# A change to a kernel

A Trainium2 kernel in raw Bass. Each change is traced through the code before it is run; then its result is given, and at the end why.

## The inputs

From the reference program:

~~~python
kernel_name = 'mk_lm_tower_d1_tok_ids1024_r4_fa41df'
~~~

The reference program's inputs, by name, type and shape:

~~~text
x: int32 [16, 256]
L0_tok_emb: float32 [8000, 256]
L0_tok_w_q: float32 [256, 256]
L0_tok_w_k: float32 [256, 256]
L0_tok_w_v: float32 [256, 256]
L0_tok_pos_enc: float32 [512, 256]
L0_attn_ln_w: float32 [256]
L0_attn_ln_b: float32 [256]
L0_attn_in_proj_w: float32 [1288, 256]
L0_attn_conv_w: float32 [768, 4]
L0_attn_conv_b: float32 [768]
L0_attn_dt_bias: float32 [8]
L0_attn_A_log: float32 [8]
L0_attn_D: float32 [8]
L0_attn_norm_w: float32 [512]
L0_attn_out_proj_w: float32 [256, 512]
L0_ffn_w_router: float32 [256, 8]
L0_ffn_w1: float32 [8, 256, 1024]
L0_ffn_w2: float32 [8, 1024, 256]
L0_ffn_bias: float32 [1, 1, 256]
~~~

## The kernel

This version passes the check below. Parts that the changes do not touch are left out, as marked.

~~~python
import concourse.bass as bass
from concourse import mybir
from contextlib import ExitStack
F32 = mybir.dt.float32
F32R = mybir.dt.float32r
BF16 = mybir.dt.bfloat16
I32 = mybir.dt.int32
U32 = mybir.dt.uint32
ALU = mybir.AluOpType
ACT = mybir.ActivationFunctionType
AX = mybir.AxisListType
P = 128
EPS = 1e-5
LOG_TERMS = [2 * c for c in (0.1401222997817208, 0.13999570405708373, 0.20010849539480854, 0.333332065661304)]
class Turn:
    def __init__(self, reg, shift=0):
        self.reg, self.shift = reg, shift
    def value(self, factor, rest):
        return self.reg * factor + (self.shift * factor + rest)
# ... lines 20 to 24 left out
    def now(self, r, p, step=None):
        step = self.steps if step is None else step
        return r.value(2 * self.steps, self.credit - 2 * self.steps + p * self.steps + step)
# ... lines 28 to 35 left out
    def now(self, r, p):
        return r.value(self.per_turn, self.credit)
# ... lines 38 to 40 left out
class Chain:
# ... lines 42 to 44 left out
    def mark(self, ins):
        self.count += 1
        ins.then_inc(self.sem, 1)
        return self.count
    def wait(self, count=None):
# ... lines 50 to 69 left out
def lm_block(nc, tokens, emb, w_qT, w_kT, w_v, pos_encT, ln_w, ln_b, in_wT, conv_w, conv_b, dt_bias, A_log,
# ... lines 71 to 74 left out
    KD = DM // P
    L = 2 * P
    NB = T // L
    PAIRS = NB // 2
    DI = out_wT.shape[0]
# ... lines 80 to 86 left out
    NE = w_router.shape[2]
# ... lines 88 to 94 left out
    ROW = slots_dram.shape[1]
    C_W0, C_E0, C_TOK = DM, DM + 2, DM + 3
    assert (L, KD, MC, NS, TAPS) == (256, 2, 6, 128, 4) and NH * P == 1024 and NE == 8 and HD * NH == 4 * P
    FRONT_LINKS, BACK_LINKS, RESIDUAL_LINKS, ROUTING_LINKS, MOE_LINKS, N_EARLY, N_SMALL = 29, 4, 4, 14, 4, 2, 10
    with ExitStack() as ctx:
# ... lines 100 to 103 left out
        def signal(name, steps=1, credit=0):
            return Signal(sem(name), steps, credit)
# ... lines 106 to 118 left out
        first = ExitStack()
        fb = lambda name, shape, dt=F32: sb(name, shape, dt, first)
# ... lines 121 to 173 left out
        across = pair("across", [P, P])
        skip_diag = fb("skip_diag", [P, KI, P])
        xdec = pair("xdec", [P, DI])
        h2 = pair("h2", [P, KD, DM])
        hb = pair("hb", [P, KD, DM])
        rows = pair("rows", [P, KD, ROW])
        v2T = pair("v2T", [P, KD, L])
        nmax = pair("nmax", [P, KD]); rsum = pair("rsum", [P, KD]); rinv = pair("rinv", [P, KD])
        stats = pair("stats", [P, KD, 6]); mv = pair("mv", [P, KD, 2])
        lnv = pair("lnv", [P, 2, KD]); lnr = pair("lnr", [P, 2, KD]); lnm = pair("lnm", [P, KD])
        hu_s = pair("hu_s", [P, KD]); shift = pair("shift", [P, 2, KD])
# ... lines 185 to 198 left out
        first.close()
# ... lines 200 to 218 left out
        bank = [[ctx.enter_context(nc.psum_tensor(f"bank{p}{i}", [P, 512], F32)) for i in range(4)]
# ... lines 220 to 235 left out
        s_diag = sem("s_diag")
        s_wqk = sem("s_wqk")
        s_template = sem("s_template")
        s_fill = sem("s_fill")
        s_dump = sem("s_dump")
        idx_ready = signal("idx_ready", 1, 2)
        gathered = dma_signal("gathered", 16 * KD, 16 * KD)
        xT_psum = signal("xT_psum"); xT_ready = signal("xT_ready")
        tT_psum = signal("tT_psum"); v_psum = signal("v_psum"); tT_ready = signal("tT_ready")
# ... lines 245 to 251 stand in the diff
        dty_ready = signal("dty_ready"); dtn_ready = signal("dtn_ready"); dtw_ready = signal("dtw_ready"); a_ready = signal("a_ready")
        seg_in = signal("seg_in", 2)
        z_psum = signal("z_psum", 2); sz_ready = signal("sz_ready", 2)
        btg_psum = signal("btg_psum"); bs_ready = signal("bs_ready"); gm_ready = signal("gm_ready")
        xs_psum = signal("xs_psum", 2); xs_ready = signal("xs_ready", 2); xdt_ready = signal("xdt_ready", 2)
        seg_psum = signal("seg_psum", 4); decay_ready = signal("decay_ready", 4)
        edec_ready = signal("edec_ready"); xdec_ready = signal("xdec_ready")
        m_ready = [signal(f"m{c}_ready") for c in range(KD)]; skip_ready = signal("skip_ready", 2)
        yd_psum = signal("yd_psum", 2); yo_psum = signal("yo_psum")
        y_ready = signal("y_ready", 2); ss_ready = signal("ss_ready")
        yT_psum = signal("yT_psum", 2); yT_ready = signal("yT_ready", 2)
        msq_ready = signal("msq_ready"); rms_ready = signal("rms_ready")
        out_psum = signal("out_psum"); h2_ready = signal("h2_ready", 1, 2)
        lv2_ready = signal("lv2_ready"); lr2_ready = signal("lr2_ready")
        nm2_ready = signal("nm2_ready"); v2_ready = signal("v2_ready"); hb_ready = signal("hb_ready")
        hb_stored = dma_signal("hb_stored", 16, 16)
        v2T_psum = signal("v2T_psum"); v2T_ready = signal("v2T_ready")
        logit_psum = signal("logit_psum"); lg_ready = signal("lg_ready"); le_ready = signal("le_ready")
        ohs_ready = signal("ohs_ready"); pos_psum = signal("pos_psum"); pos_taken = signal("pos_taken"); slot_ready = signal("slot_ready", 1, 2)
        scattered = dma_signal("scattered", 64)
        rows_free = signal("rows_free", 1, 2)
        row_info = signal("row_info"); tok_next = signal("tok_next", 1, 2)
# ... lines 274 to 298 left out
        H_BANKS, Y0, CHUNKS = 4, 2 * JS, KF
        CHUNK = 2 * KD * FF // CHUNKS
        def run_experts(loop, turn):
            with loop(1, NE // 2) as r:
                turn(r, False)
            turn(NE // 2, True)
        def bc(ap, shape):
            return ap.to_broadcast(shape)
        GROUPS = (2, 0, 1)
        XBC_BANK, Z_BANK, SEG_BANK = (2, 0, 3), (2, 0), (1, 3, 0, 2)
# ... lines 309 to 316 stand in the diff
        y_bank = bank[1][2:4]
        block = ctx.enter_context(nc.Block(no_gpsimd_drain=True))
        @block.sync
        def _(sp):
            sp.dma_start(tok_all[:, 0:N_TILES], tokens).then_inc(s_tok, 16)
            sp.dma_start(wqk_in[:, 0, :, :], w_qT.rearrange("(k p) n -> p k n", p=P)).then_inc(s_qk, 16)
            sp.dma_start(wqk_in[:, 1, :, :], w_kT.rearrange("(k p) n -> p k n", p=P)).then_inc(s_qk, 16)
            sp.dma_start(posT[:, :, :], pos_encT).then_inc(s_early, 16)
            sp.dma_start(wv[:, :, :], w_v.rearrange("(k p) n -> p k n", p=P)).then_inc(s_early, 16)
            sp.wait_ge(gathered[0], gathered.per_turn)
# ... lines 327 to 329 left out
            small = [
                (lnw[:, :], ln_w), (lnb[:, :], ln_b), (alog[:, :], bc(A_log, [P, NH])), (nw[:, :], norm_w),
                (dtb[:, :], bc(dt_bias, [P, NH])), (cw[:, :, :], conv_w), (cb[:, :], conv_b),
                (dskip[:, :], bc(D_skip, [P, NH])), (wr[:, :, :], w_router), (bias_b[:, :], bc(bias, [P, DM])),
            ]
            assert len(small) == N_SMALL
            for dst, src in small:
                sp.dma_start(dst, src).then_inc(s_small, 16)
# ... lines 338 to 341 left out
            sp.dma_start(slots_dram.rearrange("(n p) c -> p n c", p=P),
                         zero_row[:, :].unsqueeze(1).to_broadcast([P, NSLOT // P, ROW])).then_inc(s_fill, 16)
            sp.dma_start(out[T:T + CAP, :].rearrange("(j p) n -> p j n", p=P),
                         zero_row[:, 0:DM].unsqueeze(1).to_broadcast([P, JS, DM])).then_inc(s_dump, 16)
# ... lines 346 to 392 left out
        def _(pool):
# ... lines 394 to 445 left out
            def scale_w_out():
                pool.wait_ge(s_wout, 16)
                pool.wait_ge(s_small, 16 * N_SMALL)
                g.tensor_tensor(w_out[:, :, :], w_out[:, :, :], bc(nw[:, :].unsqueeze(2), [P, KI, DM]), ALU.mult)\
                    .then_inc(w_out_ready, 1)
            def gather_next(r, p):
                hold(pool, xT_psum[p], xT_psum.now(r, p))
                hold(pool, gathered[p], gathered.before(r, p))
                take_tokens(p, r.value(2 * KD, KD * p))
                hold(pool, idx_ready[p], idx_ready.now(r, p))
                gather(p)
            def norm_roots(r, p):
                pool.wait_ge(lnv_ready[p], lnv_ready.now(r, p))
                g.tensor_tensor(lnr[p][:, :, :].rearrange("p a c -> p (a c)"),
# ... lines 460 to 466 stand in the diff
                for part, a_part in ((seg_hi, a_hi), (seg_lo, a_lo)):
                    ins = g.tensor_tensor(part[p][:, c, :, :], bc(tri[:, :].unsqueeze(1), [P, NH, P]),
                                          bc(a_part[p][:, c, :].unsqueeze(2).bitcast(F32), [P, NH, P]), ALU.mult)
                ins.then_inc(seg_in[p], 1)
            def decayed_x(r, p):
                pool.wait_ge(edec_ready[p], edec_ready.now(r, p))
                pool.wait_ge(xdt_ready[p], xdt_ready.now(r, p, 1))
                g.tensor_tensor(xdec[p][:, :].rearrange("p (h d) -> p h d", h=NH),
                                xdt[p][:, 0, :].rearrange("p (h d) -> p h d", h=NH),
                                bc(edec[p][:, :].unsqueeze(2), [P, NH, HD]), ALU.mult).then_inc(xdec_ready[p], 1)
            def skip_x(r, p, c):
                pool.wait_ge(xs_ready[p], xs_ready.now(r, p, c + 1))
                g.tensor_tensor(xs[p][:, c, :].rearrange("p (h d) -> p h d", h=NH),
                                xs[p][:, c, :].rearrange("p (h d) -> p h d", h=NH),
                                bc(dskip[:, :].unsqueeze(2), [P, NH, HD]), ALU.mult).then_inc(skip_ready[p], 1)
            def skip_matrices():
                g.tensor_tensor(skip_diag[:, :, :].rearrange("p m (j d) -> p m j d", j=2),
                                bc(ident[:, :].rearrange("p (j d) -> p j d", j=2).unsqueeze(1), [P, KI, 2, HD]),
                                bc(dskip[:, :].rearrange("p (m j) -> p m j", j=2).unsqueeze(3), [P, KI, 2, HD]),
# ... lines 486 to 494 left out
            def with_bias(r, p):
                pool.wait_ge(hb_stored[p], hb_stored.before(r, p))
                pool.wait_ge(h2_ready[p], h2_ready.now(r, p))
                g.tensor_tensor(hb[p][:, :, :], h2[p][:, :, :], bc(bias_b[:, :].unsqueeze(1), [P, KD, DM]),
                                ALU.add).then_inc(hb_ready[p], 1)
            def describe_rows(t, p):
                hold(pool, tok_next[p], tok_next.now(t, p, 0))
                hold(pool, ohs_ready[p], ohs_ready.now(t, p))
                g.tensor_copy(rows[p][:, :, C_TOK].bitcast(I32), tok_iota[:, :])
                g.tensor_copy(rows[p][:, :, C_E0], topf[p][:, :, 0])
                g.tensor_tensor(rows[p][:, :, C_W0:C_W0 + 2], top[p][:, :, 0:2],
                                bc(linv[p][:, :].unsqueeze(2), [P, KD, 2]), ALU.mult).then_inc(row_info[p], 1)
                g.tensor_tensor(tok_iota[:, :], tok_iota[:, :], tok_step[:, :], ALU.add).then_inc(tok_next[p], 1)
            def scatter_rows(t, p):
# ... lines 509 to 511 left out
                for c in range(KD):
                    for k in range(2):
                        g.indirect_dma_start(
                            slots_dram, bass.IndirectOffsetOnAxis(ap=slot[p][:, 2 * c + k:2 * c + k + 1], axis=0),
                            rows[p][:, c, :], None, bounds_check=NSLOT - 1, oob_is_err=False)\
# ... lines 517 to 520 left out
            def half(p, f, b, t, nf, final=False):
                q = 1 - p
                if not f:
                    if b:
                        second_root(t, p)
                        pool.wait_ge(y_ready[q], y_ready.now(b, q, 1))
                        with_bias(Turn(b.reg, b.shift - 1), q)
# ... lines 528 to 597 left out
            def experts(r, last):
                add_results(r * 2 - 1, 0)
                if last:
# ... lines 601 to 607 left out
        def _(act):
# ... lines 609 to 612 left out
            def copy(dst, src, signal_, func=ACT.Copy, **kw):
                sc.activation(dst, src, func, **kw).then_inc(signal_, 1)
            def flat(t):
                return t.rearrange("p a b -> p (a b)")
            def query_side(r, p):
                act.wait_ge(tT_psum[p], tT_psum.now(r, p))
                copy(flat(tT[p][:, :, :]), bank[p][1][:, :], tT_ready[p])
            def score_exps(r, p):
                act.wait_ge(nmax_ready[p], nmax_ready.now(r, p))
                for c in range(KD):
                    ins = sc.activation(probs[p][:, c, :], bank[p][3][:, c * L:(c + 1) * L], ACT.Exp,
# ... lines 624 to 630 stand in the diff
                ins.then_inc(hn_ready[p], 1)
            def norm_2(t, p):
                act.wait_ge(nm2_ready[p], nm2_ready.now(t, p))
                act.wait_ge(rows_free[p], rows_free.before(t, p))
                for c in range(KD):
                    ins = sc.activation(rows[p][:, c, 0:DM], h2[p][:, c, :], ACT.Identity,
# ... lines 637 to 642 stand in the diff
                ins.then_inc(hu_ready[p], 1)
            def mixer_input(r, p):
                act.wait_ge(hnT_psum[p], hnT_psum.now(r, p))
                for dst in (hT_hi, hT):
                    for k in range(KD):
                        ins = sc.activation(dst[p][:, k, :], bank[p][1][:, k * L:(k + 1) * L], ACT.Identity,
                                            scale=lnw[:, k:k + 1], bias=lnb[:, k:k + 1])
                ins.then_inc(hT_ready[p], 1)
            def dt_exp(r, p):
# ... lines 652 to 671 left out
            def state_copy(r, p):
                act.wait_ge(btg_psum[p], btg_psum.now(r, p))
                sc.activation(across[p][:, :], bank[1 - p][3][:, 0:P], ACT.Copy)
# ... lines 675 to 678 left out
            def state_inputs(r, p):
                act.wait_ge(btg_psum[p], btg_psum.now(r, p))
                sc.activation(across[p][:, :], bank[p][3][:, 0:P], ACT.Copy)
# ... lines 682 to 690 left out
            def decayed_x(r, p):
                act.wait_ge(edec_ready[p], edec_ready.now(r, p))
                act.wait_ge(xdt_ready[p], xdt_ready.now(r, p, 1))
                for h in range(NH):
                    at = slice(h * HD, (h + 1) * HD)
                    ins = sc.activation(xdec[p][:, at], xdt[p][:, 0, at], ACT.Copy, scale=edec[p][:, h:h + 1])
# ... lines 697 to 712 left out
            def transposed_rows(t, p):
                act.wait_ge(v2T_psum[p], v2T_psum.now(t, p))
                copy(flat(v2T[p][:, :, :]), bank[p][2][:, :], v2T_ready[p])
# ... lines 716 to 802 left out
            def experts(r, last):
                for g in range(2 * NG):
                    for m in range(KF):
# ... lines 806 to 812 left out
                        if g % NG == NG - 1 and not (last and g // NG):
                            high_weights(r * 2 + g // NG, 1 - g // NG, m)
                    if last and g == 2 * NG - 2:
# ... lines 816 to 826 left out
        def _(dve):
# ... lines 828 to 830 left out
            def heads(t):
                return t.rearrange("p (h d) -> p h d", h=NH)
            prep = Chain(dve, s_prep, 0)
            dve.wait_ge(s_tok, 16)
            prep.mark(vc.tensor_scalar(tok_neg[:, :], tok_all[:, 0:N_TILES], 0.0, float(VOCAB), ALU.is_lt, ALU.mult))
            prep.wait()
            prep.mark(vc.tensor_tensor(tok_neg[:, :], tok_neg[:, :], tok_all[:, 0:N_TILES], ALU.add))
# ... lines 838 to 850 left out
            def half(p, f, b, t, nf, final=False):
                front = Chain(dve, front_chain, FRONT_LINKS, f, p)
                back = Chain(dve, back_chain, BACK_LINKS, b, 1 - p)
                routing = Chain(dve, routing_chain, ROUTING_LINKS, t, p)
                def norm_stats(ch, p, src, st6, mean_var):
                    for c in range(KD):
                        last = ch.mark(vc.bn_stats(st6[:, c, :], src[:, c, :]))
                    hold(dve, ch.sem, ch.value(last))
                    for c in range(KD):
                        last = ch.mark(vc.bn_aggr(mean_var[:, c, :], st6[:, c, :]))
# ... lines 861 to 865 left out
                def scale_v(r, p):
                    dve.wait_ge(probs_ready[p], probs_ready.now(r, p))
                    front.mark(vc.reciprocal(rinv[p][:, :], rsum[p][:, :]))
                    front.wait()
                    dve.wait_ge(v_psum[p], v_psum.now(r, p))
                    vc.tensor_tensor(v[p][:, :, :], bank[p][2][:, :].rearrange("p (c d) -> p c d", c=KD),
                                     bc(rinv[p][:, :].unsqueeze(2), [P, KD, DM]), ALU.mult).then_inc(v_ready[p], 1)
                def norm_1(r, p):
                    dve.wait_ge(o_psum[p], o_psum.now(r, p))
                    norm_stats(front, p, bank[p][0][:, :].rearrange("p (c d) -> p c d", c=KD), stats[p], mv[p])
                    vc.tensor_scalar(lnm[p][:, :], mv[p][:, :, 0], -1.0, None, ALU.mult)
# ... lines 877 to 883 left out
                def dt_in(r, p):
                    dve.wait_ge(dt_psum[p], dt_psum.now(r, p))
                    vc.tensor_tensor(dty[p][:, :, :], bank[p][1][:, 0:KD * NH].rearrange("p (c h) -> p c h", c=KD),
                                     bc(dtb[:, :].unsqueeze(1), [P, KD, NH]), ALU.add).then_inc(dty_ready[p], 1)
                def softplus(r, p, n):
# ... lines 889 to 893 left out
                    elif n <= terms + 8:
                        front.wait(softplus.last)
# ... lines 896 to 912 left out
                    elif n == terms + 6:
                        ins = vc.tensor_tensor(a_[p][:, :, :], dt_[p][:, :, :], bc(neg_a[:, :].unsqueeze(1), [P, KD, NH]),
# ... lines 915 to 920 left out
                    if n < terms + 8:
                        softplus.last = front.mark(ins)
                def conv(r, p, i):
# ... lines 924 to 926 left out
                    for back in range(1, TAPS):
                        for h in range(2):
# ... lines 929 to 931 left out
                            ins = vc.scalar_tensor_tensor(
                                out=xc[p][:, m, back:], in0=bank[p][XBC_BANK[i]][:, h * L:(h + 1) * L - back],
                                scalar=cw[:, m, TAPS - 1 - back:TAPS - back], in1=xc[p][:, m, back:],
                                op0=ALU.mult, op1=ALU.add)
                            if back < TAPS - 1:
                                done[h] = front.mark(ins)
                            elif h == 1:
                                ins.then_inc(conv_done[p], 1)
                            if i < 2:
                                softplus(r, p, 2 * (TAPS - 1) * i + 2 * (back - 1) + h)
                    if i == 1:
                        softplus(r, p, 4 * (TAPS - 1))
                def segment_inputs(r, p, part, a_part):
                    dve.wait_ge(a_ready[p], a_ready.now(r, p))
                    dve.wait_ge(seg_in[p], seg_in.now(r, p, 1))
                    ins = vc.tensor_tensor(part[p][:, 1, :, :], bc(tri[:, :].unsqueeze(1), [P, NH, P]),
                                           bc(a_part[p][:, 1, :].unsqueeze(2).bitcast(F32), [P, NH, P]), ALU.mult)
                    if part is seg_lo:
                        ins.then_inc(seg_in[p], 1)
                def mask_scores(r, p, where):
                    dve.wait_ge(bs_ready[p], bs_ready.now(r, p))
                    vc.tensor_tensor(gm[p][:, :, :], bank[where][3][:, P:3 * P].rearrange("p (c l) -> p c l", c=KD),
                                     bc(tri[:, :].unsqueeze(1), [P, KD, P]), ALU.mult).then_inc(gm_ready[p], 1)
                def times_dt_early(r, p, c):
                    dve.wait_ge(xs_psum[p], xs_psum.now(r, p, c + 1))
                    vc.tensor_tensor(heads(xdt[p][:, c, :]), heads(bank[(p, 1 - p)[c]][2][:, :]),
                                     bc(dt_[p][:, c, :].unsqueeze(2), [P, NH, HD]), ALU.mult).then_inc(xdt_ready[p], 1)
                def times_dt(r, p, c):
                    dve.wait_ge(xs_ready[p], xs_ready.now(r, p, c + 1))
                    vc.tensor_tensor(heads(xdt[p][:, c, :]), heads(bank[p][XS_BANK[c]][:, :]),
                                     bc(dt_[p][:, c, :].unsqueeze(2), [P, NH, HD]), ALU.mult).then_inc(xdt_ready[p], 1)
                def decay_scores(r, p, c):
                    dve.wait_ge(decay_ready[p], decay_ready.now(r, p, 2 * c + 2))
                    dve.wait_ge(edec_ready[p], edec_ready.now(r, p))
                    dve.wait_ge(gm_ready[p], gm_ready.now(r, p))
                    vc.tensor_tensor(seg[p][:, c, :, :], seg[p][:, c, :, :], bc(gm[p][:, c, :].unsqueeze(1), [P, NH, P]),
                                     ALU.mult).then_inc(m_ready[c][p], 1)
                def gated(r, p, c, last):
                    dve.wait_ge(sz_ready[p], sz_ready.now(r, p, c + 1))
                    back.wait(last)
                    vc.tensor_tensor(y[p][:, c, :], y[p][:, c, :], sz[p][:, c, :], ALU.mult).then_inc(y_ready[p], 1)
                def first_y(r, p):
                    dve.wait_ge(yd_psum[p], yd_psum.now(r, p, 1))
# ... lines 975 to 983 stand in the diff
                    dve.wait_ge(skip_ready[p], skip_ready.now(r, p, 2))
                    back.mark(vc.tensor_tensor(y[p][:, 1, :], y[p][:, 1, :], xs[p][:, 1, :], ALU.add))
                    back.wait()
                    dve.wait_ge(yd_psum[p], yd_psum.now(r, p))
                    own = back.mark(vc.tensor_tensor(y[p][:, 1, :], bank[p][YD_BANK[1]][:, :], y[p][:, 1, :], ALU.add))
                    gated(r, p, 1, own)
                def last_y(r, p):
                    dve.wait_ge(yd_psum[p], yd_psum.now(r, p, 1))
# ... lines 992 to 997 stand in the diff
                    gated(r, p, 1, own)
                def mean_square(r, p):
                    dve.wait_ge(ss_ready[p], ss_ready.now(r, p))
                    vc.tensor_scalar(msq[p][:, :], ss[p][:, :], 1.0 / DI, EPS, ALU.mult, ALU.add)\
                        .then_inc(msq_ready[p], 1)
                def residual_sum(r, p, where):
                    dve.wait_ge(out_psum[p], out_psum.now(r, p))
                    dve.wait_ge(rms_ready[p], rms_ready.now(r, p))
                    dve.wait_ge(hu_ready[p], hu_ready.now(r, p))
                    for c in range(KD):
                        ins = vc.scalar_tensor_tensor(out=h2[p][:, c, :], in0=bank[where][0][:, c * DM:(c + 1) * DM],
                                                      scalar=rms[p][:, c:c + 1], in1=hu[p][:, c, :],
                                                      op0=ALU.mult, op1=ALU.add)
                    ins.then_inc(h2_ready[p], 1)
                def residual_norm(r, p):
                    own = Chain(dve, residual_chain, RESIDUAL_LINKS, r, p)
                    hold(dve, h2_ready[p], h2_ready.now(r, p))
                    norm_stats(own, p, h2[p], stats2[p], mv2[p])
                    vc.tensor_scalar(lm2[p][:, :], mv2[p][:, :, 0], -1.0, None, ALU.mult)
                    vc.tensor_scalar(lv2[p][:, :], mv2[p][:, :, 1], EPS, None, ALU.add).then_inc(lv2_ready[p], 1)
                    own.close()
                def residual(r, p, where):
                    residual_sum(r, p, where)
                    residual_norm(r, p)
                def router_in(t, p):
                    dve.wait_ge(logit_psum[p], logit_psum.now(t, p))
                    logits = bank[p][3][:, 0:KD * NE].rearrange("p (c e) -> p c e", c=KD)
                    routing.mark(vc.tensor_reduce(lmax[p][:, :], logits, AX.X, ALU.max, negate=True))
                    routing.wait()
                    vc.tensor_tensor(lg[p][:, :, :], logits, bc(lmax[p][:, :].unsqueeze(2), [P, KD, NE]), ALU.add)\
                        .then_inc(lg_ready[p], 1)
                def router_top(t, p):
                    dve.wait_ge(le_ready[p], le_ready.now(t, p))
                    summed = routing.mark(vc.tensor_reduce(lsum[p][:, :], le[p][:, :, :], AX.X, ALU.add))
                    for c in range(KD):
                        last = routing.mark(vc.max(top[p][:, c, :], le[p][:, c, :]))
                    routing.wait(summed)
                    routing.mark(vc.reciprocal(linv[p][:, :], lsum[p][:, :]))
                    hold(dve, routing.sem, routing.value(last))
                    for c in range(KD):
                        routing.mark(vc.max_index(topi[p][:, c, :], top[p][:, c, :], le[p][:, c, :]))
                    routing.wait()
                    routing.mark(vc.tensor_copy(topf[p][:, :, :], topi[p][:, :, 0:2]))
                    routing.wait()
                    routing.mark(vc.tensor_tensor(oh[p][:, :, :, :].rearrange("p c k e -> p (c k) e"),
                                             bc(e_iota[:, :].unsqueeze(1), [P, 2 * KD, NE]),
                                             bc(flat(topf[p][:, :, :]).unsqueeze(2), [P, 2 * KD, NE]), ALU.is_equal))
# ... lines 1045 to 1047 left out
                def slots_of(t, p):
                    dve.wait_ge(pos_psum[p], pos_psum.now(t, p))
                    dve.wait_ge(slot_ready[p], slot_ready.before(t, p))
                    vc.tensor_tensor(ohp[p][:, :, :, :], oh[p][:, :, :, :],
                                     bc(bank[p][3][:, CHOICES:CHOICES + KD * NE].rearrange("p (c e) -> p c e", c=KD)
                                        .unsqueeze(2), [P, KD, 2, NE]), ALU.mult).then_inc(pos_taken[p], 1)
                    dve.wait_ge(pos_taken[p], pos_taken.now(t, p))
                    summed = routing.mark(vc.tensor_reduce(
# ... lines 1056 to 1059 left out
                    kept = routing.mark(vc.tensor_scalar(valid[p][:, :], offs[p][:, :], float(CAP), None, ALU.is_lt))
                    routing.wait(kept)
                    placed = routing.mark(vc.scalar_tensor_tensor(out=sl[p][:, :], in0=sl[p][:, :],
# ... lines 1063 to 1066 left out
                def describe_rows(t, p):
                    dve.wait_ge(tok_next[1 - p], tok_next.now(t, 1 - p))
                    dve.wait_ge(ohs_ready[p], ohs_ready.now(t, p))
                    vc.tensor_copy(rows[p][:, :, C_TOK].bitcast(I32), tok_iota[:, :])
                    vc.tensor_copy(rows[p][:, :, C_E0], topf[p][:, :, 0])
                    vc.tensor_tensor(rows[p][:, :, C_W0:C_W0 + 2], top[p][:, :, 0:2],
                                     bc(linv[p][:, :].unsqueeze(2), [P, KD, 2]), ALU.mult).then_inc(row_info[p], 1)
                def with_bias(r, p):
                    dve.wait_ge(hb_stored[p], hb_stored.before(r, p))
                    vc.tensor_tensor(hb[p][:, :, :], h2[p][:, :, :], bc(bias_b[:, :].unsqueeze(1), [P, KD, DM]),
                                     ALU.add).then_inc(hb_ready[p], 1)
                def count_choices(p):
                    for c in range(KD):
                        routing.mark(vc.tensor_tensor(oh_sum[:, :], oh_sum[:, :], ohs[p][:, c, :], ALU.add))
                        routing.wait()
                q = 1 - p
                if b and not f:
                    residual(t, p, p)
                    mask_scores(b, q, p)
                    segment_inputs(b, q, seg_hi, a_hi)
                    times_dt_early(b, q, 0)
                    segment_inputs(b, q, seg_lo, a_lo)
# ... lines 1089 to 1099 stand in the diff
                    routing.close()
                    return
                if f:
                    query_max(f, p)
                if b:
                    mask_scores(b, q, q)
                if f:
                    scale_v(f, p)
                if b:
                    times_dt(b, q, 0)
# ... lines 1110 to 1112 left out
                if f and not b:
                    dve.wait_ge(s_small, 16 * N_SMALL)
                    dve.wait_ge(s_nega, 1)
                    prep.mark(vc.tensor_scalar(neg_a[:, :], neg_a[:, :], -1.0, None, ALU.mult))
                    prep.wait()
                if t:
                    router_in(t, p)
                if b:
                    times_dt(b, q, 1)
                if b:
                    decay_scores(b, q, 1)
# ... lines 1124 to 1130 stand in the diff
                if b:
                    second_y(b, q)
                if f:
                    dt_in(f, p)
                if not f:
                    describe_rows(t, p)
                if t:
                    slots_of(t, p)
                if not f:
                    with_bias(t, p)
# ... lines 1141 to 1152 left out
                if b and nf:
                    residual(b, q, q)
                if f:
                    front.close()
                if b:
                    back.close()
# ... lines 1159 to 1165 left out
            prep.mark(vc.memset(e_now[:, :], 0.0))
# ... lines 1167 to 1176 left out
            def experts(r, last):
                def slot_infos(e, q):
# ... lines 1179 to 1183 left out
                    ch.mark(vc.tensor_scalar(is_first[q][:, :], xe[q][:, :, C_E0], e_now[:, :], None, ALU.is_equal))
                    ch.wait()
                    ch.mark(vc.tensor_tensor(wd[q][:, :], wd[q][:, :], is_first[q][:, :], ALU.mult))
# ... lines 1187 to 1189 left out
                    ch.mark(vc.scalar_tensor_tensor(out=unfilled[q][:, :], in0=xe[q][:, :, C_TOK].bitcast(I32),
                                                    scalar=float(T), in1=spare_row[:, :], op0=ALU.is_ge, op1=ALU.mult))
                    ch.wait()
                    ch.mark(vc.tensor_tensor(tok_slot[q][:, :], xe[q][:, :, C_TOK].bitcast(I32), unfilled[q][:, :],
# ... lines 1194 to 1212 left out
                def weigh(g):
                    q, half = g // NG, g % NG
                    for n in range(2 if last and g == 2 * NG - 2 else 4):
                        if half == NG - 1 and n >= 2 and not (last and q):
                            low_weights(r * 2 + q, 1 - q, n - 2, (w1_split, w2_split)[n - 2])
                        j = 4 * half + n
                        if last and g == 2 * NG - 1 and n == 0:
                            dve.wait_ge(fetched[1], 16 * (JS // 2))
                        dve.wait_ge(y_psum, r * (2 * JS) + (Y0 + 4 * g + n + 1 - 2 * JS))
                        if last and g == 2 * NG - 1:
# ... lines 1223 to 1229 left out
                if last is None:
# ... lines 1231 to 1241 left out
                for g in range(2 * NG):
                    split_h(g)
                    if not (last and g + 1 == 2 * NG):
                        split_x(g + 1)
                    weigh(g)
                    if last and g == 2 * NG - 2:
# ... lines 1248 to 1253 left out
                    if g + 1 == 2 * NG and not last:
# ... lines 1255 to 1258 left out
        def _(pe):
            te = nc.tensor
            def keep_clock(spare, times):
                for _ in range(times):
                    te.matmul(bank[spare][1][:, 0:P], ident[:, :], ident[:, :], start=True, stop=True)
            pe.wait_ge(s_masks, 1)
            keep_clock(1, 7)
            pe.wait_ge(s_qk, 32)
            for m in range(KD):
                for k in range(KD):
                    ins = te.matmul(bank[0][0][:, m * DM:(m + 1) * DM], wqk_in[:, 0, k, m * P:(m + 1) * P],
                                    wqk_in[:, 1, k, :], start=(k == 0), stop=(k == KD - 1))
            ins.then_inc(s_wqk, 1)
            def transposes(p, b, srcs):
                for n, src in enumerate(srcs):
                    ins = te.transpose(bank[p][b][:, n * P:(n + 1) * P], src, ident[:, :])
# ... lines 1275 to 1279 left out
            def half(p, f, b, t, nf, final=False):
                def query_side(r, p):
                    pe.wait_ge(xT_ready[p], xT_ready.now(r, p))
                    for m in range(KD):
                        for k in range(KD):
                            ins = te.matmul(bank[p][1][:, m * L:(m + 1) * L], wqk[:, k, m * P:(m + 1) * P],
                                            xT[p][:, k, :], start=(k == 0), stop=(k == KD - 1))
                    ins.then_inc(tT_psum[p], 1)
                def values(r, p):
                    for c in range(KD):
                        for k in range(KD):
                            ins = te.matmul(bank[p][2][:, c * DM:(c + 1) * DM], xT[p][:, k, c * P:(c + 1) * P],
                                            wv[:, k, :], start=(k == 0), stop=(k == KD - 1))
                    ins.then_inc(v_psum[p], 1)
                def scores(r, p):
                    pe.wait_ge(tT_ready[p], tT_ready.now(r, p))
                    for c in range(KD):
                        for k in range(KD):
                            ins = te.matmul(bank[p][3][:, c * L:(c + 1) * L], xT[p][:, k, c * P:(c + 1) * P],
                                            tT[p][:, k, :], start=(k == 0), stop=(k == KD - 1))
                    ins.then_inc(st_psum[p], 1)
                def attend(r, p):
                    pe.wait_ge(v_ready[p], v_ready.now(r, p))
                    pe.wait_ge(h2_ready[p], h2_ready.before(r, p))
                    for c in range(KD):
                        for k in range(KD):
                            ins = te.matmul(bank[p][0][:, c * DM:(c + 1) * DM], probs[p][:, k, c * P:(c + 1) * P],
                                            v[p][:, k, :], start=(k == 0), stop=(k == KD - 1))
                    ins.then_inc(o_psum[p], 1)
                def to_hT(r, p):
                    pe.wait_ge(hn_ready[p], hn_ready.now(r, p))
                    transposes(p, 1, [hn[p][:, c, k * P:(k + 1) * P] for k in range(KD) for c in range(KD)])\
                        .then_inc(hnT_psum[p], 1)
                def project(p, dst, transposed, k, tokens_, columns, first_, last_):
# ... lines 1314 to 1316 left out
                    for n, (h_, w_) in enumerate(pairs_):
                        ins = te.matmul(dst, *((w_, h_) if transposed else (h_, w_)), start=first_ and n == 0,
                                        stop=last_ and n == 2)
                    return ins
                def project_dt(r, p):
                    pe.wait_ge(w_in_split, 2 * KD)
                    pe.wait_ge(hT_ready[p], hT_ready.now(r, p))
                    for c in range(KD):
                        for k in range(KD):
                            ins = te.matmul(bank[p][1][:, c * NH:(c + 1) * NH], hT[p][:, k, c * P:(c + 1) * P],
                                            w_dt[:, k, :], start=(k == 0), stop=(k == KD - 1))
                    ins.then_inc(dt_psum[p], 1)
                def project_channels(r, p, i):
# ... lines 1330 to 1333 left out
                    if i == 1:
                        pe.wait_ge(hu_ready[p], hu_ready.now(r, p))
# ... lines 1336 to 1349 left out
                def state_inputs(r, p, where):
# ... lines 1351 to 1354 left out
                    te.matmul(bank[where][3][:, 0:P], xc[p][:, KI, 0:P], xc[p][:, KI + 1, P:2 * P], start=True, stop=True)
                    for c in range(KD):
                        te.matmul(bank[where][3][:, (c + 1) * P:(c + 2) * P], xc[p][:, KI, c * P:(c + 1) * P],
                                  xc[p][:, KI + 1, c * P:(c + 1) * P], start=True, stop=True)
                    te.matmul(bank[where][3][:, 3 * P:3 * P + NH], tri[:, :], a_[p][:, 1, :], start=True, stop=True)\
                        .then_inc(btg_psum[p], 1)
                def segment_sums(r, p, i):
# ... lines 1362 to 1373 left out
                    for part in (seg_hi, seg_lo):
                        ins = te.matmul(bank[p][SEG_BANK[i]][:, :], below_r[:, :],
                                        part[p][:, c, 4 * half:4 * half + 4, :].rearrange("p h l -> p (h l)"),
                                        start=part is seg_hi, stop=part is seg_lo)
                    ins.then_inc(seg_psum[p], 1)
                def x_to_rows(r, p, c, where=None):
                    if c == 0:
                        pe.wait_ge(sz_ready[p], sz_ready.now(r, p, 1))
                        pe.wait_ge(xc_ready[p], xc_ready.now(r, p))
                    elif where is None:
# ... lines 1384 to 1394 stand in the diff
                    if c == 0:
                        pe.wait_ge(xs_ready[p], xs_ready.now(r, p, 2))
                        pe.wait_ge(xdt_ready[p], xdt_ready.now(r, p, 2))
                    for h in range(NH):
                        ins = te.matmul(bank[p][YD_BANK[c]][:, h * HD:(h + 1) * HD], seg[p][:, c, h, :],
                                        xdt[p][:, c, h * HD:(h + 1) * HD], start=True, stop=True)
                    ins.then_inc(yd_psum[p], 1)
                def skips(r, p, c):
                    if c == 0:
                        pe.wait_ge(decay_ready[p], decay_ready.now(r, p, 1))
# ... lines 1405 to 1408 left out
                    for m in range(KI):
                        te.matmul((bank[p][YD_BANK[0]], bank[1 - p][3])[c][:, m * P:(m + 1) * P], xc[p][:, m, c * P:(c + 1) * P],
                                  skip_diag[:, m, :], start=(m == 0), stop=False)
                def own_on_skips(r, p, c):
                    pe.wait_ge(m_ready[c][p], m_ready[c].now(r, p))
                    pe.wait_ge(xdt_ready[p], xdt_ready.now(r, p, c + 1))
                    for h in range(NH):
                        ins = te.matmul((bank[p][YD_BANK[0]], bank[1 - p][3])[c][:, h * HD:(h + 1) * HD], seg[p][:, c, h, :],
                                        xdt[p][:, c, h * HD:(h + 1) * HD], start=False, stop=(h == NH - 1))
                    ins.then_inc(yd_psum[p], 1)
# ... lines 1419 to 1422 left out
                def project_rows(r, p, c, where, ks=range(KI)):
                    pe.wait_ge(w_out_ready, 1)
                    pe.wait_ge(yT_ready[p], yT_ready.now(r, p, c + 1))
                    for k in ks:
                        ins = te.matmul(bank[where][0][:, c * DM:(c + 1) * DM], yT[p][:, c, k, :], w_out[:, k, :],
# ... lines 1428 to 1434 left out
                def to_v2T(t, p):
# ... lines 1436 to 1438 left out
                    transposes(p, 2, [rows[p][:, c, k * P:(k + 1) * P] for k in range(KD) for c in range(KD)])\
                        .then_inc(v2T_psum[p], 1)
                def route(t, p):
                    pe.wait_ge(v2T_ready[p], v2T_ready.now(t, p))
                    for c in range(KD):
                        for k in range(KD):
                            ins = te.matmul(bank[p][3][:, c * NE:(c + 1) * NE], v2T[p][:, k, c * P:(c + 1) * P],
                                            wr[:, k, :], start=(k == 0), stop=(k == KD - 1))
                    ins.then_inc(logit_psum[p], 1)
                def choices_before(t, p):
                    pe.wait_ge(ohs_ready[p], ohs_ready.now(t, p))
                    for c in range(KD):
                        dst = bank[p][3][:, CHOICES + c * NE:CHOICES + (c + 1) * NE]
                        te.matmul(dst, before_b[:, :], ohs[p][:, c, :], start=True, stop=False)
                        for cc in range(c):
                            te.matmul(dst, ones_b[:, :], ohs[p][:, cc, :], start=False, stop=False)
                        ins = te.matmul(dst, ones_b[:, :], oh_sum[:, :], start=False, stop=True)
                    ins.then_inc(pos_psum[p], 1)
                q = 1 - p
                if b and not f:
                    project_z(b, q, 0)
                    project_z(b, q, 1)
                    state_inputs(b, q, p)
                    keep_clock(p, DRAIN["rows"])
                    x_to_rows(b, q, 0)
                    segment_sums(b, q, 0)
                    x_to_rows(b, q, 1, p)
# ... lines 1466 to 1477 stand in the diff
                    pe.wait_ge(h2_ready[p], h2_ready.now(t, p))
                    project_rows(b, q, 0, p, range(KI // 2))
                    to_yT(b, q, 1)
                    project_rows(b, q, 0, p, range(KI // 2, KI))
                    project_rows(b, q, 1, p)
# ... lines 1483 to 1491 stand in the diff
                    choices_before(t, p)
                    return
                if not b:
                    keep_clock(q, FILL["t"])
                if f:
                    query_side(f, p)
                if b:
                    project_z(b, q, 0)
                    project_z(b, q, 1)
                if not b:
                    keep_clock(q, FILL["scores"])
# ... lines 1503 to 1512 left out
                if not b:
                    keep_clock(q, FILL["attend"])
                if f:
                    attend(f, p)
                if t:
                    to_v2T(t, p)
                if b:
                    x_to_rows(b, q, 1)
                    segment_sums(b, q, 2)
                if t:
# ... lines 1523 to 1529 stand in the diff
                if f:
                    to_hT(f, p)
                if b:
                    own_chunk(b, q, 1)
                if t:
                    choices_before(t, p)
                if not b:
                    keep_clock(q, FILL["dt"])
                if f:
                    project_dt(f, p)
# ... lines 1540 to 1556 left out
            keep_clock(1, 2)
# ... lines 1558 to 1560 left out
            run_batches(te.Fori, half, PAIRS)
            keep_clock(0, 38)
            pe.wait_ge(part_done, 1)
            pe.sem_inc(y_psum, Y0)
            def three(out_, hi, lo, rhi, rlo, first_, last_):
                te.matmul(out_, hi, rhi, start=first_, stop=False)
                te.matmul(out_, hi, rlo, start=False, stop=False)
                return te.matmul(out_, lo, rhi, start=False, stop=last_)
            def experts(r, last):
                def turn_x(g):
# ... lines 1571 to 1574 left out
                    for k in range(KD):
                        for j in range(4):
                            ins = te.transpose(x_bank[k][:, j * P:(j + 1) * P],
# ... lines 1578 to 1604 left out
                if last is None:
                    pe.wait_ge(xe_split, 1)
                    pe.wait_ge(first_rows, 16)
                    for k, signal_ in ((0, first_half), (1, xeT_psum)):
                        for j in range(4):
                            if k == 0 and j == 2:
                                pe.wait_ge(xe_loaded[0][0], 16)
                            ins = te.transpose(x_bank[k][:, j * P:(j + 1) * P], xe[0][:, j, k * P:(k + 1) * P],
                                               ident[:, :])
                        ins.then_inc(signal_, 1)
                    keep_clock(0, 3)
                    return
                for g in range(2 * NG):
                    first_product(g)
                    if not (last and g + 1 == 2 * NG):
# ... lines 1620 to 1622 left out
            run_experts(te.Fori, experts)
# ... lines 1624 to 1663 left out
~~~

## The check

Each version is built for the chip and then run in the instruction-level simulator with its race detector on. The run must end, and the outputs must be finite and agree with the reference within bounds. A version can fail by a data race, a semaphore race, a deadlock, NaN or inf, wrong values, a read of memory that it has not written, or a refusal by the build. The simulator fills memory that was never written with NaN and refuses most reads of bytes that still belong to an earlier tile. The race detector takes semaphore waits and drains, with what follows from them, as order. Queue order serves between TensorE's matmuls and transposes, except in the row-tile case below; on another engine it does not order a compute instruction's write after an earlier compute instruction's read, whatever the distance. It also counts as data races, when nothing orders them, two engines on one PSUM bank and 32-partition quadrant, reads included; two matmuls from different row tiles of one tiling mode into one bank and quadrant; and two Pool instructions in which different Q7 cores both read or both write the same 16 partitions, the cores being counted from each operand's start partition. A wait on an engine's compute instruction covers its earlier compute instructions. Most reads of SBUF or PSUM bytes last written under another tensor's name are refused, padding included.

## Change 1, to the kernel above

~~~diff
--- before.py
+++ after.py
@@ -245,7 +245,7 @@
         st_psum = signal("st_psum"); nmax_ready = signal("nmax_ready"); probs_ready = signal("probs_ready")
         v_ready = signal("v_ready"); o_psum = signal("o_psum")
         lnv_ready = signal("lnv_ready"); lnr_ready = signal("lnr_ready")
-        hn_ready = signal("hn_ready"); hu_coef = signal("hu_coef"); hu_ready = signal("hu_ready")
+        hn_ready = signal("hn_ready"); hn_coef = signal("hn_coef"); hu_coef = signal("hu_coef"); hu_ready = signal("hu_ready")
         hnT_psum = signal("hnT_psum"); hT_ready = signal("hT_ready"); hT_split = signal("hT_split")
         dt_psum = signal("dt_psum"); xbc_psum = signal("xbc_psum", 3); tap_ready = signal("tap_ready", 3)
         conv_done = signal("conv_done", 3); xc_ready = signal("xc_ready", 3)
@@ -309,8 +309,8 @@
         CHOICES = KD * NE
         XS_BANK, YD_BANK, YT_BANK = (2, 1), (1, 0), (3, 1)
         FILL = dict(t=4, scores=4, attend=5, hT=18, dt=8)
-        DRAIN = dict(rows=2, seg2=3, state=1)
-        LAST = dict(v2T=10, route=2, choices=9)
+        DRAIN = dict(rows=2)
+        LAST = dict(first=9, v2T=2, route=2, choices=9)
         PER_TURN = 2 * NG * KF
         h_bank = bank[0]
         x_bank = bank[1][0:2]
@@ -460,7 +460,8 @@
                                 lnv[p][:, :, :].rearrange("p a c -> p (a c)"),
                                 neg_half[:, :], ALU.pow).then_inc(lnr_ready[p], 1)
                 hold(pool, lnr_ready[p], lnr_ready.now(r, p))
-                g.tensor_tensor(shift[p][:, :, :], lnr[p][:, :, :], bc(lnm[p][:, :].unsqueeze(1), [P, 2, KD]), ALU.mult)
+                g.tensor_tensor(shift[p][:, :, :], lnr[p][:, :, :], bc(lnm[p][:, :].unsqueeze(1), [P, 2, KD]), ALU.mult)\
+                    .then_inc(hn_coef[p], 1)
                 g.tensor_scalar(hu_s[p][:, :], lnr[p][:, 0, :], 1.0, 1.0, ALU.mult, ALU.add).then_inc(hu_coef[p], 1)
             def segment_inputs(r, p, c):
                 pool.wait_ge(a_ready[p], a_ready.now(r, p))
@@ -624,7 +625,7 @@
                                         bias=nmax[p][:, c:c + 1], accum_out=rsum[p][:, c:c + 1])
                 ins.then_inc(probs_ready[p], 1)
             def normed(r, p):
-                act.wait_ge(hu_coef[p], hu_coef.now(r, p))
+                act.wait_ge(hn_coef[p], hn_coef.now(r, p))
                 for c in range(KD):
                     ins = sc.activation(hn[p][:, c, :], bank[p][0][:, c * DM:(c + 1) * DM], ACT.Identity,
                                         scale=lnr[p][:, 1, c:c + 1], bias=shift[p][:, 1, c:c + 1])
@@ -637,6 +638,7 @@
                                         scale=lr2[p][:, c:c + 1], bias=nm2[p][:, c:c + 1])
                 ins.then_inc(v2_ready[p], 1)
             def residuals(r, p):
+                act.wait_ge(hu_coef[p], hu_coef.now(r, p))
                 for c in range(KD):
                     ins = sc.activation(hu[p][:, c, :], bank[p][0][:, c * DM:(c + 1) * DM], ACT.Identity,
                                         scale=hu_s[p][:, c:c + 1], bias=shift[p][:, 0, c:c + 1])
@@ -975,9 +977,9 @@
                     dve.wait_ge(skip_ready[p], skip_ready.now(r, p, 1))
                     own = back.mark(vc.tensor_tensor(y[p][:, 0, :], bank[p][YD_BANK[0]][:, :], xs[p][:, 0, :], ALU.add))
                     gated(r, p, 0, own)
-                def carried_y(r, p):
+                def carried_y(r, p, src):
                     dve.wait_ge(yo_psum[p], yo_psum.now(r, p))
-                    carried_y.last = back.mark(vc.tensor_tensor(heads(y[p][:, 1, :]), heads(bank[p][3][:, :]),
+                    carried_y.last = back.mark(vc.tensor_tensor(heads(y[p][:, 1, :]), heads(src[:, :]),
                                                                 bc(ea[p][:, :].unsqueeze(2), [P, NH, HD]), ALU.mult))
                 def second_y(r, p):
                     back.wait(carried_y.last)
@@ -992,6 +994,7 @@
                     dve.wait_ge(sz_ready[p], sz_ready.now(r, p))
                     vc.tensor_tensor(y[p][:, 0, :], bank[p][YD_BANK[0]][:, :], sz[p][:, 0, :], ALU.mult)\
                         .then_inc(y_ready[p], 1)
+                    carried_y(r, p, bank[1 - p][1])
                     back.wait(carried_y.last)
                     dve.wait_ge(yd_psum[p], yd_psum.now(r, p))
                     own = back.mark(vc.tensor_tensor(y[p][:, 1, :], bank[1 - p][3][:, :], y[p][:, 1, :], ALU.add))
@@ -1089,11 +1092,11 @@
                     decay_scores(b, q, 0)
                     times_dt_early(b, q, 1)
                     decay_scores(b, q, 1)
-                    carried_y(b, q)
                     last_y(b, q)
                     mean_square(b, q)
-                    residual(b, q, p)
+                    residual_sum(b, q, p)
                     router_in(t, p)
+                    residual_norm(b, q)
                     router_top(t, p)
                     slots_of(t, p)
                     count_choices(p)
@@ -1124,7 +1127,7 @@
                 if t:
                     router_top(t, p)
                 if b:
-                    carried_y(b, q)
+                    carried_y(b, q, bank[q][3])
                     first_y(b, q)
                 if f:
                     split_hT(f, p)
@@ -1384,11 +1387,11 @@
                         pe.wait_ge(decay_ready[p], decay_ready.now(r, p, 1))
                     transposes(p if where is None else where, XS_BANK[c] if where is None else 2, [xc[p][:, m, c * P:(c + 1) * P] for m in range(KI)])\
                         .then_inc(xs_psum[p], 1)
-                def across_chunks(r, p):
+                def across_chunks(r, p, dst):
                     pe.wait_ge(decay_ready[p], decay_ready.now(r, p, 2))
                     pe.wait_ge(bs_ready[p], bs_ready.now(r, p))
                     pe.wait_ge(xdec_ready[p], xdec_ready.now(r, p))
-                    te.matmul(bank[p][3][:, :], across[p][:, :], xdec[p][:, :], start=True, stop=True)\
+                    te.matmul(dst[:, :], across[p][:, :], xdec[p][:, :], start=True, stop=True)\
                         .then_inc(yo_psum[p], 1)
                 def own_chunk(r, p, c):
                     pe.wait_ge(m_ready[c][p], m_ready[c].now(r, p))
@@ -1466,12 +1469,10 @@
                     segment_sums(b, q, 1)
                     skips(b, q, 1)
                     skips(b, q, 0)
-                    keep_clock(p, DRAIN["seg2"])
                     segment_sums(b, q, 2)
                     segment_sums(b, q, 3)
-                    keep_clock(p, DRAIN["state"])
-                    across_chunks(b, q)
                     own_on_skips(b, q, 0)
+                    across_chunks(b, q, bank[p][1])
                     own_on_skips(b, q, 1)
                     to_yT(b, q, 0)
                     to_v2T(t, p)
@@ -1483,9 +1484,10 @@
                     route(t, p)
                     return
                 if not f:
+                    keep_clock(p, LAST["first"])
+                    choices_before(t, q)
                     keep_clock(p, LAST["v2T"])
                     to_v2T(t, p)
-                    choices_before(t, q)
                     keep_clock(p, LAST["route"])
                     route(t, p)
                     keep_clock(p, LAST["choices"])
@@ -1523,7 +1525,7 @@
                     route(t, p)
                 if b:
                     segment_sums(b, q, 3)
-                    across_chunks(b, q)
+                    across_chunks(b, q, bank[q][3])
                     own_chunk(b, q, 0)
                 if not b:
                     keep_clock(q, FILL["hT"])
~~~

### Trace

1. Hunks in order.
- Signals: adds `hn_coef`, one semaphore per parity.
- Constants: `DRAIN` keeps only `rows`; `LAST` gains `first=9`, and `v2T` becomes 2.
- Pool `norm_roots`: the `shift` multiply now increments `hn_coef[p]`.
- ACT `normed`: waits `hn_coef` instead of `hu_coef`.
- ACT `residuals`: gains the `hu_coef` wait.
- DVE `carried_y`: takes `src`.
- DVE `last_y`: calls `carried_y(r, p, bank[1 - p][1])` after the first y product.
- DVE tail half: drops the early `carried_y`, and `residual` is split around `router_in`.
- DVE normal half: passes `bank[q][3]`.
- PE `across_chunks`: takes `dst`.
- PE tail half: two `keep_clock` calls go; `across_chunks` moves behind `own_on_skips(b, q, 0)` and targets `bank[p][1]`.
- PE final half: `choices_before(t, q)` moves ahead of `to_v2T`, after nine filler matmuls.
- PE normal half: passes `bank[q][3]`.

2. Does `normed` have its operands at `hn_coef`? It reads `lnr[p][:, 1, c]`, `shift[p][:, 1, c]` and `bank[p][0]`. The increment sits on the instruction that writes `shift`. That instruction follows the `lnr` write and `hold(pool, lnr_ready[p], ...)`, and a wait on an engine's compute instruction covers its earlier compute instructions. `bank[p][0]` comes from `attend`: `norm_1` waits `o_psum`, and Pool waits `lnv_ready`, so the PE write and the DVE statistics reads precede it. `hu_s` is not read here, so losing the `hu_coef` wait costs nothing.

3. `residuals` reads `hu_s` and `shift[p][:, 0, c]`. Its new line `act.wait_ge(hu_coef[p], hu_coef.now(r, p))` covers both, because the `hu_s` instruction follows the `shift` one on Pool.

4. Can a later turn's increment meet these waits? Turn 1 raises `hn_coef[p]` to 1, turn 2 to 2. Turn 2's Pool work needs `lnv_ready`, then `o_psum`, then `attend`, which has `pe.wait_ge(h2_ready[p], h2_ready.before(r, p))`. `h2_ready` follows `residual_sum`, which waits `hu_ready`, issued by `residuals` after both waits. The same chain protects `shift` and `hu_s` from being overwritten early. No semaphore race.

5. Is there room for two more semaphores? The Trainium skill's overview gives 256 per NeuronCore. The printed signals come to about 74 pairs, plus chains and single ones. Some declarations are left out, so the total cannot be formed; nothing printed shows an overflow.

6. Parities in the tail. The last front half has parity 1, so the tail half would have p=0, q=1, and the final half p=1, q=0. PE writes `bank[p][1]` = `bank[0][1]`. DVE calls `last_y(b, q)`, whose inner `bank[1 - p][1]` is `bank[1 - 1][1]` = `bank[0][1]`. Same bank. In normal halves both sides use `bank[q][3]`, as before. The output is [128, 512] F32, 2048 bytes, one bank, with `start=True, stop=True`.

7. Is `bank[0][1]` free when `across_chunks` writes it? The tail half already writes it with `keep_clock(p, DRAIN["rows"])`, earlier on the same queue. The last users before that were batch parity 0's yd product and, from `YT_BANK`, apparently its second yT transpose. The yd read precedes y, and the ACT copy precedes `yT_ready`, on which `project_rows` waited for both chunks. Other tail targets: `project_z` in `bank[1][2]`, `bank[1][0]`; `state_inputs` in `bank[0][3]`; `segment_sums` in `bank[1][1,3,0,2]`; `x_to_rows` in `bank[1][2]` and `bank[0][2]`; skips in `bank[1][1]` and `bank[0][3]`. None is `bank[0][1]`.

8. Who overwrites `bank[0][1]` before DVE has read it? The removed `keep_clock(p, DRAIN["state"])` came before `across_chunks`; no filler on p follows. In the new DVE order the first product raises `y_ready` to step 1 before `carried_y` reads, so `to_yT(b, q, 0)` may run beside that read. `YT_BANK` gives 3 and 1 for the batch's parity; the body of `to_yT` is left out. On that reading the targets are `bank[1][3]` and `bank[1][1]`. `to_v2T` uses `bank[0][2]`, `project_rows` `bank[0][0]`, `route` `bank[0][3]`. The final half's fillers use `bank[1][1]`. The next write to `bank[0][1]` is `keep_clock(0, 38)`, after `project_rows(b, q, 1, p)`, whose wait on `yT_ready` step 2 follows y chunk 1, which follows `carried_y`.

9. Does `bank[1][3]` lose a guard? Segment sum 1 sits there, read by ACT. `across_chunks` still waits `decay_ready` step 2, earlier on the PE queue than `to_yT(b, q, 0)`, so a transpose there is still ordered.

10. Accumulation: `own_on_skips(b, q, 1)` adds into `bank[0][3]` with `start=False`. The Trainium skill's PSUM page says `first_mm` clears bits only in the bank it writes, so `across_chunks` between them does no harm in `bank[0][1]`.

11. Deadlock around yo. PE: own 0, across, own 1. DVE: `decay_scores` 0 and 1, then `last_y` waits yd step 1, `sz_ready`, yo, then full yd. Own 0 needs `m_ready[0]` and xdt step 1, which DVE gives before `last_y`. Across needs `xdec_ready`, from `edec_ready` and xdt step 1. No cycle. Chain links: `carried_y.last` is marked just before `back.wait(carried_y.last)`; the count of marks is unchanged.

12. DVE `y[p][:, 1, :]` is written by `carried_y`, now later than before, and then read behind `back.wait`. The `own` add follows as before.

13. Split residual. `router_in(t, p)` waits `logit_psum[p]`, so `residual_norm(b, q)` now depends on `route(t, p)`. Route needs `v2T_ready[p]`, from `rows[p]` of parity 0, whose statistics come from `residual(t, p, p)` at the head of the half. PE's preceding `project_rows` needs yT, already produced. `lv2_ready[q]` serves parity 1 in the final half. ACT's order there is left out; nothing printed makes parity 0's logits need parity 1's norm. `residual_norm` keeps its own `hold` on `h2_ready`, and its separate chain still closes.

14. `choices_before(t, q)` moved up: it waits `ohs_ready[0]`, from `router_top(t, p)` in the tail, independent of `to_v2T(t, 1)`. DVE's `slots_of` waits `pos_psum[0]`, so the earlier issue only helps. It writes `bank[0][3]` columns 16 to 31 after DVE's logits read, ordered by `ohs_ready`. `oh_sum` is changed by `count_choices(0)` only after `slots_of` has waited `pos_psum`. The nine fillers go to `bank[1][1]`, where this half already ran fillers first.

15. Weighing. No printed fault survives. The riskiest access is `carried_y` reading `bank[0][1]` after `y_ready` step 1; matching banks, the `yo_psum` wait and the absence of a later writer before `yT_ready` step 2 close it. Hidden parts, namely `to_yT`, ACT's tail order and the semaphore total, leave some doubt. The forecast is a pass.

Verdict before the run: it passes the check (chance of passing: 85 in 100).

### Result

The version passed the check. It also gave the right result on a Trainium2 chip.

## Why change 1 passed

A near version failed with a data race:

~~~text
PsumBankConflict: PSUM bank conflict (core 0): PE WRITE(bank13) and the earlier DVE READ(bank13) both use PSUM bank 7, partitions 0-31, and nothing orders them: the earlier instruction is DVE instruction #1284 and engine PE is only synchronized with DVE instructions through #1283.
Prior Instruction I-3034 : DVE TensorTensor wait:S[yo_psum]>=16 out=[dt.float32@y1_set+512:[[1024, 128], [1, 512]]] in=[dt.float32@bank13_set:[[512, 128], [1, 512]], dt.float32@ea1_set:[[8, 128], [1, 8], [0, 64]]] op=AluOpType.mult  update:S[back_chain]++1
[cut]
~~~

From that version to this one (the hunks that bear on the fault; 2 others are left out):

~~~diff
--- before.py
+++ after.py
@@ -978,7 +978,7 @@
                     own = back.mark(vc.tensor_tensor(y[p][:, 0, :], bank[p][YD_BANK[0]][:, :], xs[p][:, 0, :], ALU.add))
                     gated(r, p, 0, own)
-                def carried_y(r, p):
+                def carried_y(r, p, src):
                     dve.wait_ge(yo_psum[p], yo_psum.now(r, p))
-                    carried_y.last = back.mark(vc.tensor_tensor(heads(y[p][:, 1, :]), heads(bank[p][3][:, :]),
+                    carried_y.last = back.mark(vc.tensor_tensor(heads(y[p][:, 1, :]), heads(src[:, :]),
                                                                 bc(ea[p][:, :].unsqueeze(2), [P, NH, HD]), ALU.mult))
                 def second_y(r, p):
@@ -995,5 +995,5 @@
                     vc.tensor_tensor(y[p][:, 0, :], bank[p][YD_BANK[0]][:, :], sz[p][:, 0, :], ALU.mult)\
                         .then_inc(y_ready[p], 1)
-                    carried_y(r, p)
+                    carried_y(r, p, bank[1 - p][1])
                     back.wait(carried_y.last)
                     dve.wait_ge(yd_psum[p], yd_psum.now(r, p))
@@ -1388,9 +1388,9 @@
                     transposes(p if where is None else where, XS_BANK[c] if where is None else 2, [xc[p][:, m, c * P:(c + 1) * P] for m in range(KI)])\
                         .then_inc(xs_psum[p], 1)
-                def across_chunks(r, p):
+                def across_chunks(r, p, dst):
                     pe.wait_ge(decay_ready[p], decay_ready.now(r, p, 2))
                     pe.wait_ge(bs_ready[p], bs_ready.now(r, p))
                     pe.wait_ge(xdec_ready[p], xdec_ready.now(r, p))
-                    te.matmul(bank[p][3][:, :], across[p][:, :], xdec[p][:, :], start=True, stop=True)\
+                    te.matmul(dst[:, :], across[p][:, :], xdec[p][:, :], start=True, stop=True)\
                         .then_inc(yo_psum[p], 1)
                 def own_chunk(r, p, c):
@@ -1473,5 +1473,5 @@
                     segment_sums(b, q, 3)
                     own_on_skips(b, q, 0)
-                    across_chunks(b, q)
+                    across_chunks(b, q, bank[p][1])
                     own_on_skips(b, q, 1)
                     to_yT(b, q, 0)
~~~

The risky move is `carried_y`. Formerly the tail called it before `last_y`, so its bank read preceded the first y product on DVE. Now the product raises `y_ready` first and the read follows it.

The near version kept this read in `bank[p][3]`, that is bank13 for parity 1. The message shows DVE #1284, the multiply by `ea1` that reads bank13 and waits on `yo_psum`, with PE synchronized only through #1283, likely the y product just before it. The PE writer is cut from the message. It is likely `to_yT(b, q, 0)`, whose body is left out: `YT_BANK` begins with 3, and its first chunk apparently needs only the first y step.

Here `across_chunks(b, q, bank[p][1])` and `carried_y(r, p, bank[1 - p][1])` both name bank01, so on that reading the first transpose and the read use different banks. No printed tail matmul after `across_chunks` writes bank01, and the final half's fillers write bank11. `project_rows(b, q, 1, p)` waits on `yT_ready` step 2, which depends on the second y product and so on `carried_y`; later PE writes to bank01 come after that.

The deciding rule, from the check's text and the Trainium skill's PSUM page, is that two engines may not touch one bank and quadrant unordered. The normal half keeps `bank[q][3]`, with `carried_y` before `first_y` raises `y_ready`.

The trace in hindsight. The forecast was right. Step 8 decided it: it noticed that `y_ready` now precedes the `carried_y` read, so the first yT transpose may run beside it, and showed different banks with no later writer before `yT_ready` step 2. Steps 1, 4 and 5 are wrong about the semaphores, though the verdict does not rest on that: `signal` makes one semaphore with `Signal(sem(name), steps, credit)`, and `now` counts both parities on it through `2 * self.steps` and `p * self.steps`, as the message's `S[yo_psum]>=16` without a parity suggests. So `hn_coef` adds one semaphore, not two, its parity 0 values are 1, 3 and so on and its parity 1 values 2, 4 and so on, and the ordinary signals that step 5 counted are not pairs. Step 6 inferred the tail's parities from left-out driver code; the message's y1 and bank13 agree with q=1. Step 8 read `to_yT` from `YT_BANK` alone, its body being left out, and step 7 did the same for `project_z`. The pass settles the doubts over semaphore room and ACT's tail order for this build and run.

To carry over. When a PSUM read is moved behind the instruction whose increment releases another engine, list the banks that the released engine reads or writes next and check that none is the one still being read, unless a wait orders the two.
